# DLRM tower: embedding lookups, pairwise feature products and a three-layer MLP

A Trainium2 kernel in raw Bass, and a series of changes to it. Each change is traced through the code, then its result is given.

The batch of 2048 runs as eight groups of two 128-row tiles. GpSimd gathers rows of 18 tables, eight hot tables are read by one-hot matmuls, and the tensor queue transposes features, forms 27×27 gram blocks and runs the MLP of the previous group. The scalar and vector queues copy results out of PSUM and split fp32 operands into upper and lower float32r parts for `look_up` and `three_products`. The sync queue loads inputs and, in `pack`, stores `units` to `bounce` and reads it back repacked, mostly into `scratch`, which other steps reuse. The tensor, scalar and vector queues walk the same lists `FIRST_STEPS`, `STEPS` and `LAST_STEPS`, and counting semaphores order them.

## The inputs

The reference program's inputs, by name, type and shape:

~~~text
r_dense_features: float32 [2048, 128]
ids: int32 [2048, 26]
tbl_0: float32 [1000, 128]
tbl_1: float32 [125000, 128]
tbl_2: float32 [12500, 128]
tbl_3: float32 [1250, 128]
tbl_4: float32 [12500, 128]
tbl_5: float32 [1000, 128]
tbl_6: float32 [1250, 128]
tbl_7: float32 [1000, 128]
tbl_8: float32 [1000, 128]
tbl_9: float32 [1000, 128]
tbl_10: float32 [12500, 128]
tbl_11: float32 [1000, 128]
tbl_12: float32 [1250, 128]
tbl_13: float32 [1250, 128]
tbl_14: float32 [1250, 128]
tbl_15: float32 [1000, 128]
tbl_16: float32 [1000, 128]
tbl_17: float32 [12500, 128]
tbl_18: float32 [1250, 128]
tbl_19: float32 [1250, 128]
tbl_20: float32 [1000, 128]
tbl_21: float32 [1000, 128]
tbl_22: float32 [1250, 128]
tbl_23: float32 [1000, 128]
tbl_24: float32 [1250, 128]
tbl_25: float32 [12500, 128]
W_top1: float32 [607, 512]
b_top1: float32 [512]
W_top2: float32 [512, 256]
b_top2: float32 [256]
W_top3: float32 [256, 1]
~~~

## The kernel

This version passes the check below.

~~~python
from contextlib import ExitStack
import numpy as np
import concourse.bass as bass
from concourse import mybir
F32 = mybir.dt.float32
F32R = mybir.dt.float32r
F16 = mybir.dt.float16
I32 = mybir.dt.int32
ALU = mybir.AluOpType
ACT = mybir.ActivationFunctionType
P = 128
TABLES = 26
N = TABLES + 1
B = 2048
HOT_ROWS = 1000
HOT = 8
ROWS = [1000, 125000, 12500, 1250, 12500, 1000, 1250, 1000, 1000, 1000, 12500, 1000, 1250, 1250, 1250, 1000, 1000,
        12500, 1250, 1250, 1000, 1000, 1250, 1000, 1250, 12500]
HOT_TABLES = [f for f in range(TABLES) if ROWS[f] == HOT_ROWS][:HOT]
GATHERED_TABLES = [f for f in range(TABLES) if f not in HOT_TABLES]
GATHERED = len(GATHERED_TABLES)
FEATURES = [0] + [1 + f for f in GATHERED_TABLES + HOT_TABLES]
HOT_FEATURE = 1 + GATHERED
HOT_P = 125
HOT_STEPS = HOT_ROWS // HOT_P
HALF_STEPS = HOT_STEPS // 2
LOOKUPS = 2 * HOT
TILE_COUNT = B // P
GROUP = 256
GROUPS = B // GROUP
TILES = GROUP // P
SLOTS = 2 * TILES
RAW_PLACES = TILES * N // HOT_STEPS
HALF = N // 2
UNITS = HALF + 1
CHUNKS = 3
UNIT_P = UNITS * N // CHUNKS
H1, H2 = 512, 256
H1_CHUNKS, H2_CHUNKS = H1 // P, H2 // P
BLOCK = 4
TILE_BLOCKS = P // BLOCK
GROUP_BLOCKS = GROUP // BLOCK
ROUND_BLOCKS = 16
TILE_ROUNDS = TILE_BLOCKS // ROUND_BLOCKS
ROUNDS = TILES * TILE_ROUNDS
PER_BANK = 4
TILE_BANKS = -(-HOT_FEATURE // PER_BANK)
TRANSPOSE_USES = TILES * TILE_BANKS
MLP_USES = H1_CHUNKS + H2_CHUNKS + 1
STEPS = [
    "B0 G0 H0 H1 Q0 G1 H2 Q1 H3 S0 Q2 H4 Q3 H5 W0 M0 H6 W1 M1 Q4 M2 H7 W2 M3".split(),
    "G0 H8 M4 H9 Q0 M5 H10 Q1 H11 M6 H12 Q2 H13 W3 Q3 H14 W4 Q4 H15 G1".split(),
]
LAST_STEPS = [
    "G0 Q0 G1 Q1 S0 Q2 M0 Q3 M1 Q4".split(),
    "G0 G1 M2 M3 M4 M5 M6".split(),
]
FIRST_STEPS = "H0 H1 H2 Q0 H3 H4 H5 Q1 H6 H7 H8 Q2 H9 H10 H11 Q3 H12 H13 Q4 H14 H15".split()
def dlrm_tower(nc, dense, ids, hot_ids, row_numbers, tables, w1_dense, w1_again, w1_units, b1, w2, b2, w3, identity, late_rows, bounce, y):
    ctx = ExitStack()
    with ctx:
        def sb(name, shape, dtype):
            return ctx.enter_context(nc.sbuf_tensor(name, shape, dtype))
        def ps(name, shape):
            return ctx.enter_context(nc.psum_tensor(name, shape, F32))
        def sem(name):
            return ctx.enter_context(nc.semaphore(name))
        identity_sb = sb("identity_sb", [P, P], F32)
        late_sb = sb("late_sb", [P, HALF], I32)
        w1d_sb = sb("w1d_sb", [P, H1], F32)
        w1u_hi = sb("w1u_hi", [UNIT_P, CHUNKS, H1], F32R)
        w1u_lo = sb("w1u_lo", [UNIT_P, CHUNKS, H1], F32R)
        w2_hi = sb("w2_hi", [P, H1_CHUNKS, H2], F32R)
        w2_lo = sb("w2_lo", [P, H1_CHUNKS, H2], F32R)
        w3_sb = sb("w3_sb", [P, H2_CHUNKS], F32)
        b1_sb = sb("b1_sb", [P, H1_CHUNKS], F32)
        b2_sb = sb("b2_sb", [P, H2_CHUNKS], F32)
        ids_sb = sb("ids_sb", [P, SLOTS, TABLES], I32)
        rows = sb("rows", [P, TILES, HOT_FEATURE, P], F32)
        hot_ids_sb = sb("hot_ids_sb", [P, B], F16)
        selector = sb("selector", [P, HOT], F16)
        row_numbers_sb = sb("row_numbers_sb", [HOT_P, HOT_STEPS], F32)
        table_hi = sb("table_hi", [HOT_P, HOT, HOT_STEPS, P], F32R)
        table_lo = sb("table_lo", [HOT_P, HOT, HOT_STEPS, P], F32R)
        one_hot = sb("one_hot", [HOT_P, 2, HALF_STEPS, GROUP], F32R)
        embed_t = sb("embed_t", [P, SLOTS, P, N], F32)
        units = sb("units", [P, 2, UNITS, GROUP_BLOCKS], F32)
        packed_hi = sb("packed_hi", [UNIT_P, BLOCK, CHUNKS, GROUP_BLOCKS], F32R)
        packed_lo = sb("packed_lo", [UNIT_P, BLOCK, CHUNKS, GROUP_BLOCKS], F32R)
        hidden1_hi = sb("hidden1_hi", [P, H1_CHUNKS, GROUP], F32R)
        hidden1_lo = sb("hidden1_lo", [P, H1_CHUNKS, GROUP], F32R)
        scratch = sb("scratch", [P, 4, GROUP], F32)
        y_sb = sb("y_sb", [P, TILE_COUNT], F32)
        def by_chunk(at):
            return at.rearrange("p (s c q) -> p s c q", s=BLOCK, c=CHUNKS)
        packed_raw = by_chunk(scratch[0:UNIT_P, 0:CHUNKS, :].rearrange("p c b -> p (c b)"))
        hidden1_raw = scratch[:, 0:2, :]
        last_packed_raw = by_chunk(rows[0:UNIT_P, 0, 0:2 * CHUNKS, :].rearrange("p c d -> p (c d)"))
        hidden2 = scratch[:, 2:4, :]
        y_rows = scratch[0:TILE_COUNT, 0, 0:P]
        place = embed_t[0:HOT_P, TILES:SLOTS].rearrange("p t b f -> p (t b f)")
        raw_tables = []
        for k in range(HOT):
            at = k % RAW_PLACES * HOT_STEPS * P
            raw_tables.append(place[:, at:at + HOT_STEPS * P].rearrange("p (j d) -> p j d", d=P))
        landing = [scratch[:, 0:2, :].rearrange("p c b -> p (c b)"), scratch[:, 2:4, :].rearrange("p c b -> p (c b)"),
                   units[:, 1].rearrange("p k q -> p (k q)")[:, 0:H1]]
        w1a_sb = landing[2]
        transpose_ps = ps("transpose_ps", [P, 2, PER_BANK, P])
        gram_ps = ps("gram_ps", [P, 2, 512])
        hot_ids_ps = ps("hot_ids_ps", [P, 512])
        hot_ps = ps("hot_ps", [P, 512])
        mlp_ps = ps("mlp_ps", [P, 2, 512])
        weights_loaded = sem("weights_loaded")
        pieces_loaded = sem("pieces_loaded")
        const_loaded = sem("const_loaded")
        late_loaded = sem("late_loaded")
        ids_loaded = [sem(f"ids_loaded{i}") for i in range(SLOTS)]
        gathered = [[sem(f"gathered{i}_{u}") for u in range(TILE_BANKS)] for i in range(TILES)]
        dense_loaded = [sem(f"dense_loaded{i}") for i in range(TILES)]
        raw_loaded = [sem(f"raw_loaded{k}") for k in range(HOT)]
        hi_split = sem("hi_split")
        lo_split = sem("lo_split")
        hot_ids_zeroed = sem("hot_ids_zeroed")
        hot_ids_loaded = sem("hot_ids_loaded")
        selector_ready = sem("selector_ready")
        hot_ids_ready = sem("hot_ids_ready")
        one_hot_ready = sem("one_hot_ready")
        hot_ready = sem("hot_ready")
        hot_copied = sem("hot_copied")
        banks_zeroed = sem("banks_zeroed")
        weights_hi = sem("weights_hi")
        weights_lo = sem("weights_lo")
        w1_summed = sem("w1_summed")
        transposed = sem("transposed")
        embed_copied = sem("embed_copied")
        gram_ready = sem("gram_ready")
        late_copied = sem("late_copied")
        early_copied = sem("early_copied")
        units_stored = sem("units_stored")
        units_packed = sem("units_packed")
        units_hi = sem("units_hi")
        units_lo = sem("units_lo")
        hidden1_split = sem("hidden1_split")
        mlp_ready = sem("mlp_ready")
        mlp_copied = sem("mlp_copied")
        y_stored = sem("y_stored")
        pieces = [(landing[c][0:UNIT_P], w1u_hi[:, c, :], w1u_lo[:, c, :]) for c in range(CHUNKS)]
        pieces.append((scratch[:, :, :], w2_hi[:, :, :], w2_lo[:, :, :]))
        def features(u):
            return range(PER_BANK * u, min(HOT_FEATURE, PER_BANK * (u + 1)))
        def gathers(u):
            return [f for f in features(u) if f > 0]
        def gram_slot(i, first, last):
            return gram_ps[:, i % 2, 0:ROUND_BLOCKS * N].rearrange("p (q m) -> p q m", m=N)[:, :, first:last]
        def unit_slot(buf, r, first, last):
            return units[:, buf, first:last, r * ROUND_BLOCKS:(r + 1) * ROUND_BLOCKS].rearrange("p k q -> p q k")
        block = ctx.enter_context(nc.Block())
        @block.sync
        def _(sp):
            def load_ids(t, slot):
                sp.dma_start(ids_sb[:, slot, :], ids[bass.ds(t * P, P), :]).then_inc(ids_loaded[slot], 16)
            def load_dense(t, t2):
                sp.dma_start(rows[:, t2, 0, :], dense[bass.ds(t * P, P), :]).then_inc(dense_loaded[t2], 16)
            def load_hot_table(k):
                if k >= RAW_PLACES:
                    sp.wait_ge(lo_split, k - RAW_PLACES + 1)
                sp.dma_start(raw_tables[k], tables[HOT_TABLES[k]].rearrange("(p j) d -> p j d", p=HOT_P)).then_inc(
                    raw_loaded[k], 16)
            def pack(g, buf, landing):
                sp.wait_ge(early_copied, ROUNDS * (g + 1))
                sp.dma_start(bounce, units[:, buf].rearrange("p k q -> p (k q)")).then_inc(units_stored, 16)
                sp.wait_ge(units_stored, 16 * (g + 1))
                by_row = bounce.rearrange("(s n) x -> s (n x)", s=BLOCK)[:, 0:N * UNITS * GROUP_BLOCKS]
                sp.dma_start(landing.rearrange("p s c q -> p s (c q)"),
                             by_row.rearrange("s (p x) -> p s x", p=UNIT_P)).then_inc(units_packed, 16)
            def group(g, buf, loads=(True, True), last_weights=False, landing=packed_raw):
                for t2 in range(TILES):
                    if loads[0]:
                        sp.wait_ge(transposed, TRANSPOSE_USES * g + TILE_BANKS * (t2 + 1))
                        load_dense(TILES * (g + 1) + t2, t2)
                    if loads[1]:
                        load_ids(TILES * (g + 2) + t2, buf * TILES + t2)
                if last_weights:
                    sp.wait_ge(weights_lo, CHUNKS)
                    sp.dma_start(scratch[:, :, :], w2.rearrange("(c p) h -> p c h", p=P)).then_inc(weights_loaded, 16)
                    sp.dma_start(w1a_sb, w1_again).then_inc(weights_loaded, 16)
                    sp.wait_ge(weights_lo, len(pieces))
                pack(g, buf, landing)
            load_ids(0, 0)
            sp.dma_start(identity_sb[:, :], identity).then_inc(const_loaded, 16)
            sp.dma_start(row_numbers_sb[:, :], row_numbers).then_inc(const_loaded, 16)
            load_hot_table(0)
            load_hot_table(1)
            for slot in range(1, SLOTS):
                load_ids(slot, slot)
            for t2 in range(TILES):
                load_dense(t2, t2)
            sp.dma_start(late_sb[:, :], late_rows).then_inc(late_loaded, 16)
            for k in range(2, min(HOT, RAW_PLACES)):
                load_hot_table(k)
            for c in range(CHUNKS):
                sp.dma_start(pieces[c][0], w1_units.rearrange("(p c) h -> c p h", c=CHUNKS)[c]).then_inc(pieces_loaded, 16)
            sp.dma_start(w1d_sb[:, :], w1_dense).then_inc(weights_loaded, 16)
            sp.dma_start(b1_sb[:, :], b1).then_inc(weights_loaded, 16)
            sp.dma_start(b2_sb[:, :], b2).then_inc(weights_loaded, 16)
            sp.dma_start(w3_sb[:, :], w3).then_inc(weights_loaded, 16)
            for k in range(RAW_PLACES, HOT):
                load_hot_table(k)
            group(0, 0, last_weights=True)
            group(1, 1)
            for i in range(1, GROUPS // 2 - 1):
                group(2 * i, 0)
                group(2 * i + 1, 1)
            group(GROUPS - 2, 0, loads=(True, False))
            sp.wait_ge(units_packed, 16 * (GROUPS - 1))
            group(GROUPS - 1, 1, loads=(False, False), landing=last_packed_raw)
            sp.wait_ge(mlp_copied, MLP_USES * GROUPS + 2)
            sp.dma_start(y.rearrange("(t p) c -> t (p c)", p=P), y_rows).then_inc(y_stored, 16)
            sp.wait_ge(y_stored, 16)
        @block.gpsimd
        def _(pool):
            def gather(i, slot, first):
                t2 = slot % TILES
                pool.wait_ge(ids_loaded[slot], 16 * (i + 1))
                for u in range(TILE_BANKS):
                    if not first:
                        pool.wait_ge(transposed, TILE_BANKS * (SLOTS * i + slot - TILES) + u + 1)
                    for f in gathers(u):
                        table = GATHERED_TABLES[f - 1]
                        nc.gpsimd.indirect_dma_start(
                            rows[:, t2, f, :], None, tables[table],
                            bass.IndirectOffsetOnAxis(ids_sb[:, slot, table:table + 1], 0)).then_inc(gathered[t2][u], 16)
            pool.wait_ge(hot_ids_zeroed, 1)
            nc.gpsimd.dma_start(hot_ids_sb[0:HOT, :], hot_ids).then_inc(hot_ids_loaded, 16)
            for slot in range(SLOTS):
                gather(0, slot, slot < TILES)
            for i in range(1, TILE_COUNT // SLOTS):
                for slot in range(SLOTS):
                    gather(i, slot, False)
        def next_tile(g, buf, t2):
            return (g, buf, 1) if t2 == 0 else (g + 1, 1 - buf, 0)
        @block.scalar
        def _(act):
            def embed_copy(g, buf, t2, u):
                use = t2 * TILE_BANKS + u
                act.wait_ge(transposed, TRANSPOSE_USES * g + use + 1)
                f = features(u)
                out = embed_t[:, buf * TILES + t2, :, f[0]:f[-1] + 1].rearrange("p b n -> p n b")
                nc.scalar.copy(out, transpose_ps[:, use % 2, 0:len(f), :]).then_inc(embed_copied, 1)
            def mlp_copy(g, buf, m):
                act.wait_ge(mlp_ready, MLP_USES * g + m + 1)
                src = mlp_ps[:, m % 2, 0:GROUP]
                if m < H1_CHUNKS:
                    if m >= 2:
                        act.wait_ge(hidden1_split, H1_CHUNKS * g + m - 1)
                    nc.scalar.activation(hidden1_raw[:, m % 2, :], src, ACT.Relu, bias=b1_sb[:, m:m + 1])
                    nc.scalar.activation(hidden1_hi[:, m, :], src, ACT.Relu, bias=b1_sb[:, m:m + 1]).then_inc(mlp_copied, 1)
                elif m < H1_CHUNKS + H2_CHUNKS:
                    c = m - H1_CHUNKS
                    nc.scalar.activation(hidden2[:, c, :].rearrange("p (q s) -> p s q", s=BLOCK),
                                         src.rearrange("p (s q) -> p s q", s=BLOCK),
                                         ACT.Relu, bias=b2_sb[:, c:c + 1]).then_inc(mlp_copied, 1)
                else:
                    nc.scalar.copy(y_sb[:, bass.ds(g * TILES, TILES)], src[:, 0:TILES]).then_inc(mlp_copied, 1)
            def units_upper(g, landing=packed_raw):
                act.wait_ge(units_packed, 16 * (g + 1))
                nc.scalar.copy(packed_hi[:, :, :, :], landing).then_inc(units_hi, 1)
            def late_columns(g, buf, r):
                act.wait_ge(gram_ready, ROUNDS * g + r + 1)
                nc.scalar.copy(unit_slot(buf, r, 0, UNITS), gram_slot(r, HALF, N)).then_inc(late_copied, 1)
            def hot_copy(g, k, buf):
                act.wait_ge(hot_ready, LOOKUPS * g + 2 * (k + 1))
                out = embed_t[:, buf * TILES:(buf + 1) * TILES, :, HOT_FEATURE + k]
                nc.scalar.copy(out, hot_ps[:, 0:GROUP].rearrange("p (t b) -> p t b", t=TILES)).then_inc(hot_copied, 1)
            def group(g, buf, steps, mlp_before=True):
                for t2 in range(TILES):
                    for step, n in [(x[0], int(x[1:])) for x in steps[t2]]:
                        if step == "G":
                            late_columns(g, buf, t2 * TILE_ROUNDS + n)
                        elif step == "Q":
                            embed_copy(*next_tile(g, buf, t2), n)
                        elif step == "H" and n % 2 == 1:
                            hot_copy(g + 1, n // 2, 1 - buf)
                        elif step == "S" and mlp_before:
                            units_upper(g - 1)
                        elif step == "M" and mlp_before:
                            mlp_copy(g - 1, 1 - buf, n)
                        elif step == "W" and not mlp_before and n < len(pieces):
                            weights_upper(n)
            act.sem_inc(mlp_copied, 1)
            def split_hi(k):
                act.wait_ge(raw_loaded[k], 16)
                nc.scalar.copy(table_hi[:, k], raw_tables[k]).then_inc(hi_split, 1)
            def weights_upper(n):
                if n < CHUNKS:
                    act.wait_ge(pieces_loaded, 16 * CHUNKS)
                else:
                    act.wait_ge(weights_loaded, 16 * 6)
                loaded, hi, _ = pieces[n]
                nc.scalar.copy(hi, loaded).then_inc(weights_hi, 1)
            split_hi(0)
            for step, n in [(x[0], int(x[1:])) for x in FIRST_STEPS]:
                if step == "H" and n % 2 == 0 and n // 2 + 1 < HOT:
                    split_hi(n // 2 + 1)
                elif step == "H" and n % 2 == 1:
                    hot_copy(0, n // 2, 0)
                elif step == "Q":
                    embed_copy(0, 0, 0, n)
            group(0, 0, STEPS, False)
            for i in range(GROUPS // 2 - 1):
                group(2 * i + 1, 1, STEPS)
                group(2 * i + 2, 0, STEPS)
            group(GROUPS - 1, 1, LAST_STEPS)
            units_upper(GROUPS - 1, last_packed_raw)
            for m in range(MLP_USES):
                mlp_copy(GROUPS - 1, 1, m)
            act.wait_ge(mlp_ready, MLP_USES * GROUPS + 1)
            nc.scalar.copy(y_rows, mlp_ps[0:TILE_COUNT, 1, 0:P]).then_inc(mlp_copied, 1)
        @block.vector
        def _(dve):
            def early_columns(g, buf, r):
                dve.wait_ge(late_copied, ROUNDS * g + r + 1)
                rows_taken = late_sb[:, None, :].to_broadcast([P, ROUND_BLOCKS, HALF])
                nc.vector.copy_predicated(unit_slot(buf, r, 1, UNITS), rows_taken, gram_slot(r, 0, HALF)).then_inc(
                    early_copied, 1)
            def make_one_hot(g, n, first=False):
                k, half = n // 2, n % 2
                if not first:
                    dve.wait_ge(hot_ready, LOOKUPS * g + n - 1)
                if half == 0:
                    dve.wait_ge(hot_ids_ready, HOT * g + k + 1)
                steps = slice(half * HALF_STEPS, (half + 1) * HALF_STEPS)
                ids_over = hot_ids_ps[0:HOT_P, None, 0:GROUP].to_broadcast([HOT_P, HALF_STEPS, GROUP])
                numbers_over = row_numbers_sb[:, steps, None].to_broadcast([HOT_P, HALF_STEPS, GROUP])
                nc.vector.tensor_tensor(one_hot[:, half], ids_over, numbers_over, ALU.is_equal).then_inc(one_hot_ready, 1)
            def lower(whole, hi, lo):
                return nc.vector.tensor_tensor(lo, whole, hi.bitcast(F32), ALU.subtract)
            def split_lo(k):
                dve.wait_ge(hi_split, k + 1)
                lower(raw_tables[k], table_hi[:, k], table_lo[:, k]).then_inc(lo_split, 1)
            def units_lower(g, landing=packed_raw):
                dve.wait_ge(units_hi, g + 1)
                lower(landing, packed_hi[:, :, :, :], packed_lo[:, :, :, :]).then_inc(units_lo, 1)
            def hidden1_lower(g, m):
                dve.wait_ge(mlp_copied, MLP_USES * g + m + 2)
                lower(hidden1_raw[:, m % 2, :], hidden1_hi[:, m, :], hidden1_lo[:, m, :]).then_inc(hidden1_split, 1)
            def group(g, buf, steps, mlp_before=True):
                for t2 in range(TILES):
                    for step, n in [(x[0], int(x[1:])) for x in steps[t2]]:
                        if step == "G":
                            early_columns(g, buf, t2 * TILE_ROUNDS + n)
                        elif step == "B":
                            make_one_hot(g + 1, 0)
                            make_one_hot(g + 1, 1)
                        elif step == "H" and n + 2 < LOOKUPS:
                            make_one_hot(g + 1, n + 2)
                        elif step == "S" and mlp_before:
                            units_lower(g - 1)
                        elif step == "M" and mlp_before and n < H1_CHUNKS:
                            hidden1_lower(g - 1, n)
                        elif step == "W" and not mlp_before and n < len(pieces):
                            dve.wait_ge(weights_hi, n + 1)
                            lower(*pieces[n]).then_inc(weights_lo, 1)
                        elif step == "W" and not mlp_before and n == len(pieces):
                            dve.wait_ge(weights_loaded, 16 * 6)
                            nc.vector.tensor_tensor(w1d_sb[:, :], w1d_sb[:, :], w1a_sb, ALU.add).then_inc(w1_summed, 1)
            nc.vector.memset(hot_ids_sb[:, :], 0.0).then_inc(hot_ids_zeroed, 1)
            nc.vector.memset(gram_ps[:, :, :], 0.0).then_inc(banks_zeroed, 1)
            dve.wait_ge(const_loaded, 16 * 2)
            nc.vector.tensor_copy(selector[:, :], identity_sb[:, 0:HOT]).then_inc(selector_ready, 1)
            make_one_hot(0, 0, first=True)
            split_lo(0)
            make_one_hot(0, 1, first=True)
            for step, n in [(x[0], int(x[1:])) for x in FIRST_STEPS]:
                if step == "H" and n % 2 == 0 and n // 2 + 1 < HOT:
                    split_lo(n // 2 + 1)
                if step == "H" and n + 2 < LOOKUPS:
                    make_one_hot(0, n + 2)
            dve.wait_ge(late_loaded, 16)
            group(0, 0, STEPS, False)
            for i in range(GROUPS // 2 - 1):
                group(2 * i + 1, 1, STEPS)
                group(2 * i + 2, 0, STEPS)
            group(GROUPS - 1, 1, LAST_STEPS)
            units_lower(GROUPS - 1, last_packed_raw)
            for m in range(H1_CHUNKS):
                hidden1_lower(GROUPS - 1, m)
        @block.tensor
        def _(pe):
            def transposes(g, buf, t2, u, first=False):
                use = t2 * TILE_BANKS + u
                if u == 0:
                    pe.wait_ge(dense_loaded[t2], 16 * (g + 1))
                pe.wait_ge(gathered[t2][u], 16 * len(gathers(u)) * (g + 1))
                if not (first and use < 2):
                    pe.wait_ge(embed_copied, TRANSPOSE_USES * g + use - 1)
                for i, f in enumerate(features(u)):
                    last = nc.tensor.transpose(transpose_ps[:, use % 2, i, :], rows[:, t2, f, :], identity_sb[:, :])
                last.then_inc(transposed, 1)
            def broadcast_ids(g, k):
                nc.tensor.matmul(hot_ids_ps[0:HOT_P, 0:GROUP], selector[:, k:k + 1].to_broadcast([P, HOT_P]),
                                 hot_ids_sb[:, bass.ds(g * GROUP, GROUP)],
                                 start=True, stop=True).then_inc(hot_ids_ready, 1)
            def look_up(g, n, first=False):
                k, half = n // 2, n % 2
                pe.wait_ge(one_hot_ready, LOOKUPS * g + n + 1)
                if half == 0 and first:
                    pe.wait_ge(lo_split, k + 1)
                if half == 0 and not (first and k == 0):
                    pe.wait_ge(hot_copied, HOT * g + k)
                for j in range(HALF_STEPS):
                    step = half * HALF_STEPS + j
                    for table in (table_hi, table_lo):
                        last = nc.tensor.matmul(hot_ps[:, 0:GROUP], table[:, k, step, :], one_hot[:, half, j, :],
                                                start=(step == 0 and table is table_hi),
                                                stop=(step == HOT_STEPS - 1 and table is table_lo))
                last.then_inc(hot_ready, 1)
                if half == 0 and k + 1 < HOT:
                    pe.wait_ge(one_hot_ready, LOOKUPS * g + n + 2)
                    broadcast_ids(g, k + 1)
            def gram(g, buf, t2, n, first):
                r = t2 * TILE_ROUNDS + n
                if n == 0:
                    done = (t2 + 1) * TILE_BANKS
                    pe.wait_ge(embed_copied, TRANSPOSE_USES * g + done)
                    pe.wait_ge(hot_copied, HOT * (g + 1))
                if not (first and r < 2):
                    pe.wait_ge(early_copied, ROUNDS * g + r - 1)
                slot = buf * TILES + t2
                for q in range(ROUND_BLOCKS):
                    for s in range(BLOCK):
                        b = (n * ROUND_BLOCKS + q) * BLOCK + s
                        last = nc.tensor.matmul(gram_ps[32 * s:32 * s + N, r % 2, q * N:(q + 1) * N],
                                                embed_t[:, slot, b, :], embed_t[:, slot, b, :], start=True, stop=True)
                last.then_inc(gram_ready, 1)
            def dense_columns(buf):
                whole = embed_t[:, buf * TILES:(buf + 1) * TILES, :, 0]
                return whole.rearrange("p t (q s) -> p s t q", s=BLOCK)
            def three_products(out, w, x, start, stop):
                nc.tensor.matmul(out, w[0], x[0], start=start, stop=False)
                nc.tensor.matmul(out, w[0], x[1], start=False, stop=False)
                return nc.tensor.matmul(out, w[1], x[0], start=False, stop=stop)
            def mlp(g, buf, m):
                out = mlp_ps[:, m % 2, 0:GROUP]
                need = H1_CHUNKS + H2_CHUNKS if m == H1_CHUNKS + H2_CHUNKS else max(m - 1, 0)
                pe.wait_ge(mlp_copied, MLP_USES * g + need + 1)
                if m < H1_CHUNKS:
                    h = slice(m * P, (m + 1) * P)
                    nc.tensor.matmul(out, w1d_sb[:, h], dense_columns(buf), start=True, stop=False)
                    if m == 0:
                        pe.wait_ge(units_lo, g + 1)
                    for c in range(CHUNKS):
                        last = three_products(out, (w1u_hi[:, c, h], w1u_lo[:, c, h]),
                                              (packed_hi[:, :, c, :], packed_lo[:, :, c, :]), False, c == CHUNKS - 1)
                elif m < H1_CHUNKS + H2_CHUNKS:
                    h = slice((m - H1_CHUNKS) * P, (m - H1_CHUNKS + 1) * P)
                    for c in range(H1_CHUNKS):
                        if m == H1_CHUNKS:
                            pe.wait_ge(hidden1_split, H1_CHUNKS * g + c + 1)
                        last = three_products(out, (w2_hi[:, c, h], w2_lo[:, c, h]),
                                              (hidden1_hi[:, c, :], hidden1_lo[:, c, :]), c == 0, c == H1_CHUNKS - 1)
                else:
                    for t in range(TILES):
                        for c in range(H2_CHUNKS):
                            last = nc.tensor.matmul(out[:, t:t + 1], hidden2[:, c, t * P:(t + 1) * P], w3_sb[:, c:c + 1],
                                                    start=(c == 0), stop=(c == H2_CHUNKS - 1))
                last.then_inc(mlp_ready, 1)
            def group(g, buf, steps, first=False):
                for t2 in range(TILES):
                    for step, n in [(x[0], int(x[1:])) for x in steps[t2]]:
                        if step == "G":
                            gram(g, buf, t2, n, first)
                        elif step == "Q":
                            transposes(*next_tile(g, buf, t2), n)
                        elif step == "B":
                            broadcast_ids(g + 1, 0)
                        elif step == "H":
                            look_up(g + 1, n)
                        elif step == "M" and not first:
                            mlp(g - 1, 1 - buf, n)
            pe.wait_ge(const_loaded, 16 * 2)
            pe.wait_ge(selector_ready, 1)
            pe.wait_ge(hot_ids_loaded, 16)
            broadcast_ids(0, 0)
            for step, n in [(x[0], int(x[1:])) for x in FIRST_STEPS]:
                if step == "H":
                    look_up(0, n, first=True)
                else:
                    transposes(0, 0, 0, n, first=True)
            pe.wait_ge(banks_zeroed, 1)
            group(0, 0, STEPS, first=True)
            pe.wait_ge(w1_summed, 1)
            pe.wait_ge(weights_loaded, 16 * 6)
            pe.wait_ge(weights_lo, len(pieces))
            for i in range(GROUPS // 2 - 1):
                group(2 * i + 1, 1, STEPS)
                group(2 * i + 2, 0, STEPS)
            group(GROUPS - 1, 1, LAST_STEPS)
            for m in range(MLP_USES):
                mlp(GROUPS - 1, 1, m)
            pe.wait_ge(mlp_copied, MLP_USES * GROUPS + 1)
            nc.tensor.transpose(mlp_ps[0:TILE_COUNT, 1, 0:P], y_sb[:, :], identity_sb[:, :]).then_inc(mlp_ready, 1)
def unit_rows():
    def pair(i, j):
        i, j = min(i, j), max(i, j)
        return P + i * N - i * (i + 1) // 2 + (j - i - 1)
    seen, rows = set(), -np.ones((N, UNITS), int)
    for k in range(UNITS):
        for n in range(N):
            m = k - 1 if k and k <= n < k + HALF else HALF + k
            row = pair(FEATURES[n], FEATURES[m]) if n != m else -1
            if row not in seen | {-1}:
                seen.add(row)
                rows[n, k] = row
    assert len(seen) == N * (N - 1) // 2
    return rows.reshape(-1)
def by_partition(x):
    return np.ascontiguousarray(x.reshape(-1, P).T)
def kernel(**inputs):
    import concourse.bacc as bacc
    from concourse.bass_utils import run_bass_kernel_spmd
    a = {name: np.asarray(x) for name, x in inputs.items()}
    pairs = P + N * (N - 1) // 2
    w1 = a["W_top1"]
    where = unit_rows()
    w1_units = np.zeros((UNITS * N, H1), w1.dtype)
    w1_units[where >= 0] = w1[where[where >= 0]]
    late = np.zeros((BLOCK, 32, HALF), np.int32)
    for k in range(1, UNITS):
        late[:, k:k + HALF, k - 1] = 1
    given = {
        "dense": a["r_dense_features"], "ids": a["ids"], "hot_ids": np.ascontiguousarray(a["ids"].T[HOT_TABLES]),
        "row_numbers": np.arange(HOT_ROWS, dtype=np.float32).reshape(HOT_P, HOT_STEPS),
        **{f"table{f}": a[f"tbl_{f}"] for f in range(TABLES)},
        "w1_dense": np.ascontiguousarray(w1[0:P]), "w1_again": np.ascontiguousarray(w1[pairs:]), "w1_units": w1_units,
        "b1": by_partition(a["b_top1"]), "w2": a["W_top2"], "b2": by_partition(a["b_top2"]), "w3": by_partition(a["W_top3"]),
        "identity": np.eye(P, dtype=np.float32), "late_rows": late.reshape(P, HALF),
    }
    nc = bacc.Bacc("TRN2", target_bir_lowering=False, num_devices=1)
    aps = {n: nc.dram_tensor(n, x.shape, mybir.dt.from_np(x.dtype), kind="ExternalInput").ap() for n, x in given.items()}
    y = nc.dram_tensor("y", (B, 1), F32, kind="ExternalOutput").ap()
    bounce = nc.dram_tensor("bounce", (P, UNITS * GROUP_BLOCKS), F32, kind="Internal").ap()
    tables = [aps.pop(f"table{f}") for f in range(TABLES)]
    dlrm_tower(nc, tables=tables, bounce=bounce, y=y, **aps)
    result = run_bass_kernel_spmd(nc, [given], core_ids=[0])
    return result.results[0]["y"]
~~~

## The check

Each version is built for the chip and then run in the instruction-level simulator with its race detector on. The run must end, and the outputs must be finite and agree with the reference within bounds. A version can fail by a data race (a PSUM bank conflict among them), a semaphore race, a deadlock, NaN or inf, wrong values, a read of memory that it has not written, or a refusal by the build. The simulator fills memory that was never written with NaN and refuses most reads of bytes that still belong to an earlier tile.

## Change 1, to the kernel above

~~~diff
--- before.py
+++ after.py
@@ -46,14 +46,15 @@
 PER_BANK = 4
 TILE_BANKS = -(-HOT_FEATURE // PER_BANK)
 TRANSPOSE_USES = TILES * TILE_BANKS
+GATE_BANK = 2
 MLP_USES = H1_CHUNKS + H2_CHUNKS + 1
 STEPS = [
-    "B0 G0 H0 H1 Q0 G1 H2 Q1 H3 S0 Q2 H4 Q3 H5 W0 M0 H6 W1 M1 Q4 M2 H7 W2 M3".split(),
-    "G0 H8 M4 H9 Q0 M5 H10 Q1 H11 M6 H12 Q2 H13 W3 Q3 H14 W4 Q4 H15 G1".split(),
+    "B0 G0 H0 Q0 G1 H1 H2 Q1 H3 S0 Q2 H4 W0 M0 H5 W1 M1 Q3 M2 H6 W2 M3 Q4 H7".split(),
+    "G0 H8 Q0 G1 M4 H9 M5 H10 Q1 H11 M6 H12 Q2 H13 W3 H14 Q3 W4 Q4 H15".split(),
 ]
 LAST_STEPS = [
-    "G0 Q0 G1 Q1 S0 Q2 M0 Q3 M1 Q4".split(),
-    "G0 G1 M2 M3 M4 M5 M6".split(),
+    "G0 Q0 G1 Q1 S0 Q2 M0 M1 Q3 M2 M3 Q4".split(),
+    "G0 G1 M4 M5 M6".split(),
 ]
 FIRST_STEPS = "H0 H1 H2 Q0 H3 H4 H5 Q1 H6 H7 H8 Q2 H9 H10 H11 Q3 H12 H13 Q4 H14 H15".split()
 def dlrm_tower(nc, dense, ids, hot_ids, row_numbers, tables, w1_dense, w1_again, w1_units, b1, w2, b2, w3, identity, late_rows, bounce, y):
@@ -90,13 +91,13 @@
         hidden1_hi = sb("hidden1_hi", [P, H1_CHUNKS, GROUP], F32R)
         hidden1_lo = sb("hidden1_lo", [P, H1_CHUNKS, GROUP], F32R)
         scratch = sb("scratch", [P, 4, GROUP], F32)
+        hidden2 = sb("hidden2", [P, H2_CHUNKS, GROUP], F32)
         y_sb = sb("y_sb", [P, TILE_COUNT], F32)
         def by_chunk(at):
             return at.rearrange("p (s c q) -> p s c q", s=BLOCK, c=CHUNKS)
         packed_raw = by_chunk(scratch[0:UNIT_P, 0:CHUNKS, :].rearrange("p c b -> p (c b)"))
         hidden1_raw = scratch[:, 0:2, :]
         last_packed_raw = by_chunk(rows[0:UNIT_P, 0, 0:2 * CHUNKS, :].rearrange("p c d -> p (c d)"))
-        hidden2 = scratch[:, 2:4, :]
         y_rows = scratch[0:TILE_COUNT, 0, 0:P]
         place = embed_t[0:HOT_P, TILES:SLOTS].rearrange("p t b f -> p (t b f)")
         raw_tables = []
@@ -226,6 +227,8 @@
                 for u in range(TILE_BANKS):
                     if not first:
                         pool.wait_ge(transposed, TILE_BANKS * (SLOTS * i + slot - TILES) + u + 1)
+                    if u == GATE_BANK and not first:
+                        pool.wait_ge(gram_ready, TILE_ROUNDS * (SLOTS * i + slot))
                     for f in gathers(u):
                         table = GATHERED_TABLES[f - 1]
                         nc.gpsimd.indirect_dma_start(
~~~

The change reorders `STEPS` and `LAST_STEPS`, gives `hidden2` a buffer of its own, and makes `gather` wait on `gram_ready` before bank `GATE_BANK`. Two things are to be checked: whether the `gram_ready` count awaited by `gather` is reached without the tensor queue first needing those gathered rows, and whether each `packed_raw` landing in `scratch` comes after the last read of `hidden1_raw` by `hidden1_lower`.

`TILE_ROUNDS * (SLOTS * i + slot)` is 2T for batch tile T, so bank 2 of its gathers waits for both gram rounds of tiles 0 to T-1. The `Q` steps that need tile T stand in the list whose `G0` and `G1` run tile T-1. Both lists of `STEPS`, and the first of `LAST_STEPS`, put no `Q` step but `Q0` before `G1`, and `Q0` needs bank 0, which is not gated. The count 2T is therefore reached before the tensor queue waits for `gathered[t2][2]`. Tiles 0 and 1 pass `first`.

Except in the last group, `pack(g)` writes `scratch[0:UNIT_P, 0:CHUNKS, :]` after `early_copied` reaches 4(g+1), which the vector queue raises at `G1` of the second list. `hidden1_lower(g - 1, n)` runs at `M0` to `M3` of the first list. The Trainium skill's page "PSUM — Partial Sum Buffer" states that VectorE's queue is strict FIFO, so the last read precedes that increment. `M4` to `M6` follow this `G1`, but `hidden2` now lies outside `scratch`, so the landing touches nothing they use.

Verdict: it passes the check.

Result: the version passed the check.

## Change 2, on top of change 1

~~~diff
--- before.py
+++ after.py
@@ -91,13 +91,13 @@
         hidden1_hi = sb("hidden1_hi", [P, H1_CHUNKS, GROUP], F32R)
         hidden1_lo = sb("hidden1_lo", [P, H1_CHUNKS, GROUP], F32R)
         scratch = sb("scratch", [P, 4, GROUP], F32)
-        hidden2 = sb("hidden2", [P, H2_CHUNKS, GROUP], F32)
         y_sb = sb("y_sb", [P, TILE_COUNT], F32)
         def by_chunk(at):
             return at.rearrange("p (s c q) -> p s c q", s=BLOCK, c=CHUNKS)
         packed_raw = by_chunk(scratch[0:UNIT_P, 0:CHUNKS, :].rearrange("p c b -> p (c b)"))
         hidden1_raw = scratch[:, 0:2, :]
         last_packed_raw = by_chunk(rows[0:UNIT_P, 0, 0:2 * CHUNKS, :].rearrange("p c d -> p (c d)"))
+        hidden2 = scratch[:, 2:4, :]
         y_rows = scratch[0:TILE_COUNT, 0, 0:P]
         place = embed_t[0:HOT_P, TILES:SLOTS].rearrange("p t b f -> p (t b f)")
         raw_tables = []
~~~

The change removes the separate `hidden2` buffer and makes `hidden2` a view of `scratch[:, 2:4, :]` again, keeping the step order. Two things are to be checked: whether `units_upper` has finished reading `packed_raw` before `mlp_copy` writes `hidden2`, and whether the next group's DMA into `packed_raw` is held until the matmuls of `mlp` have read `hidden2`.

In the first list `S0` stands before `M0`. `units_upper` reads `packed_raw` on the scalar queue, `units_lower` reads it on the vector queue, and `mlp` at `m == 0` waits `pe.wait_ge(units_lo, g + 1)`. `mlp_copy` first writes `hidden2` at m = 4, after `mlp_ready` reaches 7g+5, so both reads are over by then.

`packed_raw` covers planes 0 to 2 of `scratch`, and `hidden2` now covers planes 2 and 3; they share plane 2. In group 1, `M4` to `M6` belong to group 0's MLP, and the second list begins `G0 H8 Q0 G1 M4`. `pack(1)` waits for `early_copied` 8 and `units_stored` 32. The eighth `early_columns` is the vector queue's `G1`, and `G1` precedes `M4` on the tensor and scalar queues, which run both.

Both counts can be reached while the scalar queue has yet to write `hidden2[:, 0, :]` at `M4`. `pack` has no wait on `mlp_copied`, and that write waits only for `mlp_ready` 5. The DMA and the activation both write plane 2 with no order between them: a data race.

Verdict: it fails with a data race.

Result: the version failed with a data race.

~~~text
RaceCondition: Single-core race (core 0)
WRITE(scratch) without proper synchronization with prior op WRITE(scratch) which is Activation instruction #71, but this WRITE is only synchronized with Activation instructions through #70. The current op is SDMA packets on HWDGE queue of SP (qSPDynamicHW) engines 0,1,2,3,4,5,6,7,8,9,10,11,12,13 (#37 on engine 0).
Prior Instruction I-1268 : ACT Activation wait:S[mlp_ready]>=5 out=[dt.float32@scratch_set+512:[[1024, 128], [1, 4], [4, 64]]] in=[dt.float32@mlp_ps_set:[[1024, 128], [1, 256]], dt.float32@b2_sb_set:[[2, 128], [1, 1]], 1, 0] func=ActivationFunctionType.Relu  update:S[mlp_copied]++1
[cut]
~~~

## Change 3, to the kernel above

This one passes the check and is taken as given; a later change starts from it.

~~~diff
--- before.py
+++ after.py
@@ -48,11 +48,11 @@
 TRANSPOSE_USES = TILES * TILE_BANKS
 MLP_USES = H1_CHUNKS + H2_CHUNKS + 1
 STEPS = [
-    "B0 G0 H0 H1 Q0 G1 H2 Q1 H3 S0 Q2 H4 Q3 H5 W0 M0 H6 W1 M1 Q4 M2 H7 W2 M3".split(),
-    "G0 H8 M4 H9 Q0 M5 H10 Q1 H11 M6 H12 Q2 H13 W3 Q3 H14 W4 Q4 H15 G1".split(),
+    "B0 D0 G0 H0 H1 Q0 G1 H2 Q1 H3 S0 Q2 H4 Q3 H5 W0 M0 H6 W1 M1 Q4 M2 H7 W2 M3".split(),
+    "G0 H8 M4 H9 Q0 M5 H10 Q1 H11 M6 H12 Q2 H13 W3 Q3 H14 W4 Q4 H15 W5 G1".split(),
 ]
 LAST_STEPS = [
-    "G0 Q0 G1 Q1 S0 Q2 M0 Q3 M1 Q4".split(),
+    "D0 G0 Q0 G1 Q1 S0 Q2 M0 Q3 M1 Q4".split(),
     "G0 G1 M2 M3 M4 M5 M6".split(),
 ]
 FIRST_STEPS = "H0 H1 H2 Q0 H3 H4 H5 Q1 H6 H7 H8 Q2 H9 H10 H11 Q3 H12 H13 Q4 H14 H15".split()
@@ -68,6 +68,8 @@
         identity_sb = sb("identity_sb", [P, P], F32)
         late_sb = sb("late_sb", [P, HALF], I32)
         w1d_sb = sb("w1d_sb", [P, H1], F32)
+        w1d_hi = sb("w1d_hi", [P, H1], F32R)
+        w1d_lo = sb("w1d_lo", [P, H1], F32R)
         w1u_hi = sb("w1u_hi", [UNIT_P, CHUNKS, H1], F32R)
         w1u_lo = sb("w1u_lo", [UNIT_P, CHUNKS, H1], F32R)
         w2_hi = sb("w2_hi", [P, H1_CHUNKS, H2], F32R)
~~~

## Change 4, on top of change 3

~~~diff
--- before.py
+++ after.py
@@ -89,6 +89,8 @@
         units = sb("units", [P, 2, UNITS, GROUP_BLOCKS], F32)
         packed_hi = sb("packed_hi", [UNIT_P, BLOCK, CHUNKS, GROUP_BLOCKS], F32R)
         packed_lo = sb("packed_lo", [UNIT_P, BLOCK, CHUNKS, GROUP_BLOCKS], F32R)
+        dense_hi = sb("dense_hi", [P, BLOCK, GROUP_BLOCKS], F32R)
+        dense_lo = sb("dense_lo", [P, BLOCK, GROUP_BLOCKS], F32R)
         hidden1_hi = sb("hidden1_hi", [P, H1_CHUNKS, GROUP], F32R)
         hidden1_lo = sb("hidden1_lo", [P, H1_CHUNKS, GROUP], F32R)
         scratch = sb("scratch", [P, 4, GROUP], F32)
@@ -141,6 +143,8 @@
         early_copied = sem("early_copied")
         units_stored = sem("units_stored")
         units_packed = sem("units_packed")
+        dense_split_hi = sem("dense_split_hi")
+        dense_split_lo = sem("dense_split_lo")
         units_hi = sem("units_hi")
         units_lo = sem("units_lo")
         hidden1_split = sem("hidden1_split")
@@ -149,10 +153,16 @@
         y_stored = sem("y_stored")
         pieces = [(landing[c][0:UNIT_P], w1u_hi[:, c, :], w1u_lo[:, c, :]) for c in range(CHUNKS)]
         pieces.append((scratch[:, :, :], w2_hi[:, :, :], w2_lo[:, :, :]))
+        pieces.append((w1d_sb[:, :], w1d_hi[:, :], w1d_lo[:, :]))
         def features(u):
             return range(PER_BANK * u, min(HOT_FEATURE, PER_BANK * (u + 1)))
         def gathers(u):
             return [f for f in features(u) if f > 0]
+        def dense_columns(buf):
+            whole = embed_t[:, buf * TILES:(buf + 1) * TILES, :, 0]
+            return whole.rearrange("p t (q s) -> p s t q", s=BLOCK)
+        def by_tile(columns):
+            return columns[:, :, :].rearrange("p s (t q) -> p s t q", t=TILES)
         def gram_slot(i, first, last):
             return gram_ps[:, i % 2, 0:ROUND_BLOCKS * N].rearrange("p (q m) -> p q m", m=N)[:, :, first:last]
         def unit_slot(buf, r, first, last):
@@ -187,7 +197,8 @@
                     sp.wait_ge(weights_lo, CHUNKS)
                     sp.dma_start(scratch[:, :, :], w2.rearrange("(c p) h -> p c h", p=P)).then_inc(weights_loaded, 16)
                     sp.dma_start(w1a_sb, w1_again).then_inc(weights_loaded, 16)
-                    sp.wait_ge(weights_lo, len(pieces))
+                    sp.wait_ge(weights_lo, CHUNKS + 1)
+                    sp.wait_ge(w1_summed, 1)
                 pack(g, buf, landing)
             load_ids(0, 0)
             sp.dma_start(identity_sb[:, :], identity).then_inc(const_loaded, 16)
@@ -265,6 +276,11 @@
                                          ACT.Relu, bias=b2_sb[:, c:c + 1]).then_inc(mlp_copied, 1)
                 else:
                     nc.scalar.copy(y_sb[:, bass.ds(g * TILES, TILES)], src[:, 0:TILES]).then_inc(mlp_copied, 1)
+            def dense_upper(g, buf):
+                if g >= 1:
+                    act.wait_ge(mlp_ready, MLP_USES * (g - 1) + H1_CHUNKS)
+                act.wait_ge(embed_copied, TRANSPOSE_USES * (g + 1))
+                nc.scalar.copy(by_tile(dense_hi), dense_columns(buf)).then_inc(dense_split_hi, 1)
             def units_upper(g, landing=packed_raw):
                 act.wait_ge(units_packed, 16 * (g + 1))
                 nc.scalar.copy(packed_hi[:, :, :, :], landing).then_inc(units_hi, 1)
@@ -284,6 +300,8 @@
                             embed_copy(*next_tile(g, buf, t2), n)
                         elif step == "H" and n % 2 == 1:
                             hot_copy(g + 1, n // 2, 1 - buf)
+                        elif step == "D" and mlp_before:
+                            dense_upper(g - 1, 1 - buf)
                         elif step == "S" and mlp_before:
                             units_upper(g - 1)
                         elif step == "M" and mlp_before:
@@ -297,8 +315,10 @@
             def weights_upper(n):
                 if n < CHUNKS:
                     act.wait_ge(pieces_loaded, 16 * CHUNKS)
+                elif n == CHUNKS:
+                    act.wait_ge(weights_loaded, 16 * 6)
                 else:
-                    act.wait_ge(weights_loaded, 16 * 6)
+                    act.wait_ge(w1_summed, 1)
                 loaded, hi, _ = pieces[n]
                 nc.scalar.copy(hi, loaded).then_inc(weights_hi, 1)
             split_hi(0)
@@ -314,6 +334,7 @@
                 group(2 * i + 1, 1, STEPS)
                 group(2 * i + 2, 0, STEPS)
             group(GROUPS - 1, 1, LAST_STEPS)
+            dense_upper(GROUPS - 1, 1)
             units_upper(GROUPS - 1, last_packed_raw)
             for m in range(MLP_USES):
                 mlp_copy(GROUPS - 1, 1, m)
@@ -341,6 +362,10 @@
             def split_lo(k):
                 dve.wait_ge(hi_split, k + 1)
                 lower(raw_tables[k], table_hi[:, k], table_lo[:, k]).then_inc(lo_split, 1)
+            def dense_lower(g, buf):
+                dve.wait_ge(dense_split_hi, g + 1)
+                nc.vector.tensor_tensor(by_tile(dense_lo), dense_columns(buf), by_tile(dense_hi).bitcast(F32),
+                                        ALU.subtract).then_inc(dense_split_lo, 1)
             def units_lower(g, landing=packed_raw):
                 dve.wait_ge(units_hi, g + 1)
                 lower(landing, packed_hi[:, :, :, :], packed_lo[:, :, :, :]).then_inc(units_lo, 1)
@@ -357,14 +382,19 @@
                             make_one_hot(g + 1, 1)
                         elif step == "H" and n + 2 < LOOKUPS:
                             make_one_hot(g + 1, n + 2)
+                        elif step == "D" and mlp_before:
+                            dense_lower(g - 1, 1 - buf)
                         elif step == "S" and mlp_before:
                             units_lower(g - 1)
                         elif step == "M" and mlp_before and n < H1_CHUNKS:
                             hidden1_lower(g - 1, n)
-                        elif step == "W" and not mlp_before and n < len(pieces):
+                        elif step == "W" and not mlp_before and n <= CHUNKS:
                             dve.wait_ge(weights_hi, n + 1)
                             lower(*pieces[n]).then_inc(weights_lo, 1)
                         elif step == "W" and not mlp_before and n == len(pieces):
+                            dve.wait_ge(weights_hi, n)
+                            lower(*pieces[n - 1]).then_inc(weights_lo, 1)
+                        elif step == "W" and not mlp_before:
                             dve.wait_ge(weights_loaded, 16 * 6)
                             nc.vector.tensor_tensor(w1d_sb[:, :], w1d_sb[:, :], w1a_sb, ALU.add).then_inc(w1_summed, 1)
             nc.vector.memset(hot_ids_sb[:, :], 0.0).then_inc(hot_ids_zeroed, 1)
@@ -385,6 +415,7 @@
                 group(2 * i + 1, 1, STEPS)
                 group(2 * i + 2, 0, STEPS)
             group(GROUPS - 1, 1, LAST_STEPS)
+            dense_lower(GROUPS - 1, 1)
             units_lower(GROUPS - 1, last_packed_raw)
             for m in range(H1_CHUNKS):
                 hidden1_lower(GROUPS - 1, m)
~~~

The change splits the dense columns and `w1d_sb` into upper and lower parts on the scalar and vector queues, while the matmuls keep their old operands. Two things are to be checked: whether `weights_upper`, `lower` and the `w1a_sb` addition meet their `W` steps in an order that `w1_summed` and `weights_lo` allow, and whether `dense_lower` reads `embed_t` before `embed_copy` overwrites it.

`pieces` now has five entries, with `w1d_sb` at index 4. In group 0 the vector queue lowers pieces 0 to 3 at `W0` to `W3`, adds `w1a_sb` at `W4`, and lowers piece 4 at `W5`. The scalar queue's `weights_upper(4)` at `W4` waits for `w1_summed` 1; that addition waits only for `weights_loaded` 96, whose last two loads go out once `weights_lo` is 3. `W5` waits for `weights_hi` 5, which `weights_upper(4)` raises. Every wait names an earlier or matching step, and `weights_lo` ends at 5, the count the tensor queue awaits.

`dense_lower(g - 1, 1 - buf)` reads column 0 of group g-1's slots at `D0` of group g. The next writer of that column is `embed_copy` at `Q0` of the second list. Its transpose follows `G0` of that list, r = 2, on the tensor queue, and that `gram` waits for `early_copied` 4g+1. The vector queue raises this count at its first `G0`, behind `D0` in the same FIFO. `hot_copy` writes only columns 19 and up, so the read comes first.

Verdict: it passes the check.

Result: the version passed the check.

## Change 5, on top of change 4

~~~diff
--- before.py
+++ after.py
@@ -467,9 +467,6 @@
                         last = nc.tensor.matmul(gram_ps[32 * s:32 * s + N, r % 2, q * N:(q + 1) * N],
                                                 embed_t[:, slot, b, :], embed_t[:, slot, b, :], start=True, stop=True)
                 last.then_inc(gram_ready, 1)
-            def dense_columns(buf):
-                whole = embed_t[:, buf * TILES:(buf + 1) * TILES, :, 0]
-                return whole.rearrange("p t (q s) -> p s t q", s=BLOCK)
             def three_products(out, w, x, start, stop):
                 nc.tensor.matmul(out, w[0], x[0], start=start, stop=False)
                 nc.tensor.matmul(out, w[0], x[1], start=False, stop=False)
@@ -480,7 +477,9 @@
                 pe.wait_ge(mlp_copied, MLP_USES * g + need + 1)
                 if m < H1_CHUNKS:
                     h = slice(m * P, (m + 1) * P)
-                    nc.tensor.matmul(out, w1d_sb[:, h], dense_columns(buf), start=True, stop=False)
+                    if m == 0:
+                        pe.wait_ge(dense_split_lo, g + 1)
+                    three_products(out, (w1d_hi[:, h], w1d_lo[:, h]), (dense_hi[:, :, :], dense_lo[:, :, :]), True, False)
                     if m == 0:
                         pe.wait_ge(units_lo, g + 1)
                     for c in range(CHUNKS):
@@ -523,7 +522,6 @@
                     transposes(0, 0, 0, n, first=True)
             pe.wait_ge(banks_zeroed, 1)
             group(0, 0, STEPS, first=True)
-            pe.wait_ge(w1_summed, 1)
             pe.wait_ge(weights_loaded, 16 * 6)
             pe.wait_ge(weights_lo, len(pieces))
             for i in range(GROUPS // 2 - 1):
~~~

The change makes `mlp` form its dense term by `three_products` over the split operands, and replaces the `w1_summed` wait by reliance on `weights_lo`. Two things are to be checked: whether `dense_hi` and `dense_lo` stay unchanged from the `dense_split_lo` wait until the last `mlp` matmul that reads them, and whether `weights_lo` at `len(pieces)` implies that `w1d_hi` and `w1d_lo` are complete.

`mlp(g, buf, m)` reads `dense_hi` and `dense_lo` for m = 0 to 3, after waiting for `dense_split_lo` g+1 at m = 0. The next writer of `dense_hi` is the `dense_upper` call of group g+1, which waits for `mlp_ready` 7g+4. `mlp` raises `mlp_ready` once per m on its last matmul, so that count means m = 3 has ended; the Trainium skill's page "TensorE: Matmul & The Clock Gate" states that matmuls complete in program order, which covers the earlier reads. `dense_lower` of group g+1 waits for `dense_split_hi` g+2, raised by that same `dense_upper`, so `dense_lo` is rewritten later still.

All `weights_lo` increments come from the vector queue: pieces 0 to 3 at `W0` to `W3`, then piece 4 at `W5`. The fifth therefore marks `w1d_lo`. Its instruction waits for `weights_hi` 5, the copy into `w1d_hi`, which itself waited for `w1_summed` 1. `pe.wait_ge(weights_lo, len(pieces))` thus covers the addition and both parts, and `mlp` no longer reads `w1d_sb`.

Verdict: it passes the check.

Result: the version passed the check.

## Change 6, to the kernel above

~~~diff
--- before.py
+++ after.py
@@ -48,8 +48,8 @@
 TRANSPOSE_USES = TILES * TILE_BANKS
 MLP_USES = H1_CHUNKS + H2_CHUNKS + 1
 STEPS = [
-    "B0 G0 H0 H1 Q0 G1 H2 Q1 H3 S0 Q2 H4 Q3 H5 W0 M0 H6 W1 M1 Q4 M2 H7 W2 M3".split(),
-    "G0 H8 M4 H9 Q0 M5 H10 Q1 H11 M6 H12 Q2 H13 W3 Q3 H14 W4 Q4 H15 G1".split(),
+    "B0 G0 G1 H0 Q0 H1 Q1 H2 Q2 H3 Q3 S0 H4 Q4 H5 W0 M0 H6 W1 M1 M2 H7 W2 M3".split(),
+    "G0 G1 H8 Q0 M4 H9 Q1 M5 H10 Q2 H11 Q3 M6 H12 Q4 H13 W3 H14 W4 H15".split(),
 ]
 LAST_STEPS = [
     "G0 Q0 G1 Q1 S0 Q2 M0 Q3 M1 Q4".split(),
~~~

The change reorders `STEPS` so that `G1` directly follows `G0` in both tiles and the lookups, transposes and MLP steps come after. Two things are to be checked: whether the waits in `gram`, `look_up` and `transposes` can all be met in the new order, and whether the DMA into `packed_raw` that `early_copied` releases comes after the last read of `hidden2` in `scratch`.

`gram` at round r waits for `early_copied` 4g+r-1, the copy two rounds back. `G0` also waits for the embedding copies that end at `Q4` of the list before it, and for `hot_copied` 8(g+1), complete at `H15` of the previous group. `look_up` waits for one-hots made at `B0` or an earlier `H` step, and `transposes` for the copy two uses back. All three compute queues walk the same list and each of these waits points backwards, so these are met.

`packed_raw` is planes 0 to 2 of `scratch`, and `hidden2` is planes 2 and 3. The second list now begins `G0 G1 H8 Q0 M4`. In group 1, `early_copied` reaches 8 at that `G1`, which releases `pack(1)`; after `units_stored` 32 its DMA writes plane 2.

`M4` to `M6` of group 0's MLP come later on every queue that runs them. `mlp_copy` at `M4` writes `hidden2[:, 0, :]`, plane 2, after waiting only for `mlp_ready` 5; the scalar queue's last wait on `units_packed`, at `S0`, was for 16. Neither write waits for the other, and `M6` reads `hidden2` later still: a data race.

Verdict: it fails with a data race.

Result: the version failed with a data race.

~~~text
RaceCondition: Single-core race (core 0)
WRITE(scratch) without proper synchronization with prior op WRITE(scratch) that updates units_packed to 32, but this WRITE only waited on units_packed >= 16. The prior op is SDMA packets on HWDGE queue of SP (qSPDynamicHW) engines 0,1,2,3,4,5,6,7,8,9,10,11,12,13 (#37 on engine 0).
Prior Instruction I-101 :  SP DMACopy wait:S[units_stored]>=32 out=[dt.float32@scratch_set:[[1024, 126], [192, 4], [1, 192]]] in=[dt.float32@bounce_set:[[192, 126], [28672, 4], [1, 192]]] queue=qSPDynamicHW mode=Copy oob_is_err=True cce_op=AluOpType.bypass single_packet=False ant_dge_precooked=True  update:S[units_packed]+=16
[cut]
~~~

## Change 7, on top of change 4

~~~diff
--- before.py
+++ after.py
@@ -300,8 +300,6 @@
                             embed_copy(*next_tile(g, buf, t2), n)
                         elif step == "H" and n % 2 == 1:
                             hot_copy(g + 1, n // 2, 1 - buf)
-                        elif step == "D" and mlp_before:
-                            dense_upper(g - 1, 1 - buf)
                         elif step == "S" and mlp_before:
                             units_upper(g - 1)
                         elif step == "M" and mlp_before:
@@ -315,10 +313,8 @@
             def weights_upper(n):
                 if n < CHUNKS:
                     act.wait_ge(pieces_loaded, 16 * CHUNKS)
-                elif n == CHUNKS:
+                else:
                     act.wait_ge(weights_loaded, 16 * 6)
-                else:
-                    act.wait_ge(w1_summed, 1)
                 loaded, hi, _ = pieces[n]
                 nc.scalar.copy(hi, loaded).then_inc(weights_hi, 1)
             split_hi(0)
@@ -467,9 +463,6 @@
                         last = nc.tensor.matmul(gram_ps[32 * s:32 * s + N, r % 2, q * N:(q + 1) * N],
                                                 embed_t[:, slot, b, :], embed_t[:, slot, b, :], start=True, stop=True)
                 last.then_inc(gram_ready, 1)
-            def dense_columns(buf):
-                whole = embed_t[:, buf * TILES:(buf + 1) * TILES, :, 0]
-                return whole.rearrange("p t (q s) -> p s t q", s=BLOCK)
             def three_products(out, w, x, start, stop):
                 nc.tensor.matmul(out, w[0], x[0], start=start, stop=False)
                 nc.tensor.matmul(out, w[0], x[1], start=False, stop=False)
@@ -480,7 +473,9 @@
                 pe.wait_ge(mlp_copied, MLP_USES * g + need + 1)
                 if m < H1_CHUNKS:
                     h = slice(m * P, (m + 1) * P)
-                    nc.tensor.matmul(out, w1d_sb[:, h], dense_columns(buf), start=True, stop=False)
+                    if m == 0:
+                        pe.wait_ge(dense_split_lo, g + 1)
+                    three_products(out, (w1d_hi[:, h], w1d_lo[:, h]), (dense_hi[:, :, :], dense_lo[:, :, :]), True, False)
                     if m == 0:
                         pe.wait_ge(units_lo, g + 1)
                     for c in range(CHUNKS):
@@ -523,7 +518,6 @@
                     transposes(0, 0, 0, n, first=True)
             pe.wait_ge(banks_zeroed, 1)
             group(0, 0, STEPS, first=True)
-            pe.wait_ge(w1_summed, 1)
             pe.wait_ge(weights_loaded, 16 * 6)
             pe.wait_ge(weights_lo, len(pieces))
             for i in range(GROUPS // 2 - 1):
~~~

The change moves the dense matmuls to the split operands, removes the `D` branch from the scalar `group`, and makes `weights_upper` wait on `weights_loaded` for every piece past `CHUNKS`. Two things are to be checked: whether `weights_upper` copies `w1d_sb` only after the `w1a_sb` addition, and whether `dense_split_hi` reaches each count that `dense_lower` awaits.

`w1d_sb` is `pieces[4]`, so the scalar queue copies it into `w1d_hi` at `W4` of group 0. `weights_upper(4)` now takes the branch `act.wait_ge(weights_loaded, 16 * 6)`. The vector queue's `W4` waits for the same 96 and then writes `w1d_sb` in place with the `w1a_sb` addition. Its latest wait on the scalar queue's weight copies is `weights_hi` 4 at `W3`, which covers pieces 0 to 3. One count releases both the copy's read and the addition's write, and nothing orders them: a data race on `w1d_sb`, in which `w1d_hi` can take values from before the addition.

`dense_split_hi` holds a second fault. Without the `D` branch the scalar queue calls `dense_upper` only after `group(GROUPS - 1, 1, LAST_STEPS)`. At `D0` of group 1 the vector queue waits for count 1 and finds 0; the tensor queue stops at `H2`, lacking `one_hot_ready` 35; the scalar queue stops at `Q1`, lacking that transpose. The circle closes in group 1, whereas `W4` is met in group 0, so the race comes first.

Verdict: it fails with a data race.

Result: the version failed with a data race.

~~~text
RaceCondition: Single-core race (core 0)
WRITE(w1d_sb) without proper synchronization with prior op READ(w1d_sb) which is Activation instruction #45, but this WRITE is only synchronized with Activation instructions through #43.
Prior Instruction I-1205 : ACT TensorCopy wait:S[weights_loaded]>=96 out=[dt.float32r@w1d_hi_set:[[512, 128], [1, 512]]] in=[dt.float32@w1d_sb_set:[[512, 128], [1, 512]]]  update:S[weights_hi]++1
Current Instruction I-1791 : DVE TensorTensor wait:S[weights_loaded]>=96 out=[dt.float32@w1d_sb_set:[[512, 128], [1, 512]]] in=[dt.float32@w1d_sb_set:[[512, 128], [1, 512]], dt.float32@units_set+896:[[1792, 128], [1, 512]]] op=AluOpType.add  update:S[w1_summed]++1
~~~

## Change 8, on top of change 1

~~~diff
--- before.py
+++ after.py
@@ -98,6 +98,7 @@
         packed_raw = by_chunk(scratch[0:UNIT_P, 0:CHUNKS, :].rearrange("p c b -> p (c b)"))
         hidden1_raw = scratch[:, 0:2, :]
         last_packed_raw = by_chunk(rows[0:UNIT_P, 0, 0:2 * CHUNKS, :].rearrange("p c d -> p (c d)"))
+        hidden2 = scratch[:, 2:4, :]
         y_rows = scratch[0:TILE_COUNT, 0, 0:P]
         place = embed_t[0:HOT_P, TILES:SLOTS].rearrange("p t b f -> p (t b f)")
         raw_tables = []
@@ -227,8 +228,6 @@
                 for u in range(TILE_BANKS):
                     if not first:
                         pool.wait_ge(transposed, TILE_BANKS * (SLOTS * i + slot - TILES) + u + 1)
-                    if u == GATE_BANK and not first:
-                        pool.wait_ge(gram_ready, TILE_ROUNDS * (SLOTS * i + slot))
                     for f in gathers(u):
                         table = GATHERED_TABLES[f - 1]
                         nc.gpsimd.indirect_dma_start(
~~~

The change rebinds `hidden2` to `scratch[:, 2:4, :]` while its separate allocation remains, and removes the `gram_ready` wait from `gather`. Two things are to be checked: whether the DMA into `packed_raw` waits until `mlp` has finished with the previous group's `hidden2`, and whether the `transposed` wait alone keeps `gather` from overwriting `rows` still to be read.

The second assignment rebinds the name, so `mlp_copy` and `mlp` both use `scratch[:, 2:4, :]` and the separate tensor stays idle. `packed_raw` is planes 0 to 2 of `scratch`, so plane 2 is shared. The second list of `STEPS` still begins `G0 H8 Q0 G1 M4`. In group 1 the eighth `early_columns`, at `G1`, releases `pack(1)`, which then needs only `units_stored` 32 before its DMA writes plane 2.

Group 0's `M4`, `M5` and `M6` stand behind that `G1` on every queue that runs them. At `M4` the scalar queue writes `hidden2[:, 0, :]` after `mlp_ready` 5, and `M6` reads it on the tensor queue. `pack` waits for neither `mlp_copied` nor `mlp_ready`, so the DMA and the scalar write reach plane 2 unordered: a data race.

For tile T, `gather` waits at bank u for `transposed` 5(T-2)+u+1, raised by the last transpose of that bank of tile T-2. The transposes are the only readers of the gathered `rows`; `gram` reads `embed_t`. Removing the `gram_ready` wait leaves that place ordered.

Verdict: it fails with a data race.

Result: the version failed with a data race.

~~~text
RaceCondition: Single-core race (core 0)
WRITE(scratch) without proper synchronization with prior op WRITE(scratch) which is Activation instruction #71, but this WRITE is only synchronized with Activation instructions through #70. The current op is SDMA packets on HWDGE queue of SP (qSPDynamicHW) engines 0,1,2,3,4,5,6,7,8,9,10,11,12,13 (#37 on engine 0).
Prior Instruction I-1254 : ACT Activation wait:S[mlp_ready]>=5 out=[dt.float32@scratch_set+512:[[1024, 128], [1, 4], [4, 64]]] in=[dt.float32@mlp_ps_set:[[1024, 128], [1, 256]], dt.float32@b2_sb_set:[[2, 128], [1, 1]], 1, 0] func=ActivationFunctionType.Relu  update:S[mlp_copied]++1
[cut]
~~~
